# A change to a kernel

A Trainium2 kernel in raw Bass for eight cores. Each change is traced through the code before it is run; then its result is given, and at the end why.

## The inputs

From the reference program:

~~~python
kernel_name = 'mk_seq_preln_d1_jaxref_1024_0b9fb0'
def setup_inputs(seed: int = 0):
    np.random.seed(seed)
    _w = jnp.asarray
    def _L0_attn_setup():
        import jax, jax.numpy as jnp
        import numpy as np
        D_MODEL = 1024
        NUM_HEADS = 16
        HEAD_DIM = D_MODEL // NUM_HEADS
        BATCH = 4
        SEQ = 2048
        def circulant(x, c, b):
            d = c.shape[0]
            y = jnp.fft.irfft(jnp.fft.rfft(x, axis=-1) * jnp.fft.rfft(c), n=d, axis=-1)
            return y + b
        key = jax.random.key(seed)
        ks = jax.random.split(key, 9)
        scale = 1.0 / np.sqrt(D_MODEL)
        inp = {'x': jax.random.normal(ks[0], (BATCH, SEQ, D_MODEL), dtype=jnp.float32), 'wq_c': jax.random.normal(ks[1], (D_MODEL,), dtype=jnp.float32) * scale, 'wq_b': jnp.zeros((D_MODEL,), dtype=jnp.float32), 'wk_c': jax.random.normal(ks[2], (D_MODEL,), dtype=jnp.float32) * scale, 'wk_b': jnp.zeros((D_MODEL,), dtype=jnp.float32), 'wv_c': jax.random.normal(ks[3], (D_MODEL,), dtype=jnp.float32) * scale, 'wv_b': jnp.zeros((D_MODEL,), dtype=jnp.float32), 'wo_c': jax.random.normal(ks[4], (D_MODEL,), dtype=jnp.float32) * scale, 'wo_b': jnp.zeros((D_MODEL,), dtype=jnp.float32)}
        return inp
    _L0_attn_in = _L0_attn_setup()
    def _L0_ffn_setup():
        import jax, jax.numpy as jnp
        import numpy as np
        B, S, D = (1, 2048, 1024)
        E, K, F = (8, 2, 1408)
        NS = 2
        SCALE = 2.5
        def _swiglu_mlp(x, wg, wu, wd):
            return jax.nn.silu(x @ wg) * (x @ wu) @ wd
        key = jax.random.key(seed)
        ks = jax.random.split(key, 8)
        s = 0.02
        return {'hidden_states': jax.random.normal(ks[0], (B, S, D), jnp.float32), 'gate_w': jax.random.normal(ks[1], (E, D), jnp.float32) * s, 'w_gate': jax.random.normal(ks[2], (E, D, F), jnp.float32) * s, 'w_up': jax.random.normal(ks[3], (E, D, F), jnp.float32) * s, 'w_down': jax.random.normal(ks[4], (E, F, D), jnp.float32) * s, 'sw_gate': jax.random.normal(ks[5], (D, F * NS), jnp.float32) * s, 'sw_up': jax.random.normal(ks[6], (D, F * NS), jnp.float32) * s, 'sw_down': jax.random.normal(ks[7], (F * NS, D), jnp.float32) * s}
    _L0_ffn_in = _L0_ffn_setup()
    _d = {
        "L0_attn_x": _L0_attn_in["x"],
        "L0_attn_wq_c": _L0_attn_in["wq_c"],
        "L0_attn_wq_b": _L0_attn_in["wq_b"],
        "L0_attn_wk_c": _L0_attn_in["wk_c"],
        "L0_attn_wk_b": _L0_attn_in["wk_b"],
        "L0_attn_wv_c": _L0_attn_in["wv_c"],
        "L0_attn_wv_b": _L0_attn_in["wv_b"],
        "L0_attn_wo_c": _L0_attn_in["wo_c"],
        "L0_attn_wo_b": _L0_attn_in["wo_b"],
        "L0_ffn_gate_w": _L0_ffn_in["gate_w"],
        "L0_ffn_w_gate": _L0_ffn_in["w_gate"],
        "L0_ffn_w_up": _L0_ffn_in["w_up"],
        "L0_ffn_w_down": _L0_ffn_in["w_down"],
        "L0_ffn_sw_gate": _L0_ffn_in["sw_gate"],
        "L0_ffn_sw_up": _L0_ffn_in["sw_up"],
        "L0_ffn_sw_down": _L0_ffn_in["sw_down"],
    }
    _x0 = _d["L0_attn_x"]
    _d["L0_attn_x"] = jax.random.normal(jax.random.fold_in(jax.random.key(seed), 1), (4, 4096, 1024), dtype=_x0.dtype)
    del _x0
    return _d
~~~

## The kernel

This version passes the check below. Parts that the changes do not touch are left out, as marked.

~~~python
import numpy as np
from contextlib import ExitStack
import concourse.bass as bass
import concourse.mybir as mybir
from concourse.bass_utils import run_bass_kernel_spmd
F32 = mybir.dt.float32
BF16 = mybir.dt.bfloat16
I32 = mybir.dt.int32
AF = mybir.ActivationFunctionType
ALU = mybir.AluOpType
AX = mybir.AxisListType
SEQ, OWN, D = 4096, 2048, 1024
NDT = 8
NH, HD, NPAIR = 16, 64, 8
NTF, NTO = 32, 16
NCH = 4
NKC = 8
E, F, FS = 8, 1408, 2816
EPS = 1e-5
NFT, NFS = 11, 22
BLK = 256
NBLK = OWN * 2 // BLK + E - 1
NSLOT = NBLK * BLK
NPR = (NFT + 1) // 2
NPC = 2 * NDT + NFT
UA, UR = 0, 2 * NFS
UB = UR + NPR * NBLK
DA, DR = 0, 16
DB = DR + 4 * NBLK
SPC = 32
SPP = SPC * NCH
NSTEP = SPP * NPAIR
NPT = 6
NQK = NCH + NKC
NJOB = NQK + 8
NGRP = NJOB // 2
GRP_STEPS, GRP_WORK = 12, 11
def group_slots(q):
    return 2 * NDT if 2 * q < NQK else 8 * NDT
def slots_at(u):
    q, i = u // GRP_STEPS, u % GRP_STEPS
    if q >= NGRP or i >= GRP_WORK:
        return q, range(0)
    n, f = group_slots(q) // 2, (GRP_WORK + 1) // 2
    lo, hi = (0, f) if i < f else (f, GRP_WORK)
    w = [4 if (u - i + k) % SPC == 1 else 1 for k in range(lo, hi)]
    done = (0 if i < f else n)
    return q, range(done + n * sum(w[:i - lo]) // sum(w), done + n * sum(w[:i - lo + 1]) // sum(w))
def jobs_at(u):
    q, i = u // GRP_STEPS, u % GRP_STEPS
    return (2 * q, 2 * q + 1) if q < NGRP and i == GRP_WORK - 1 else ()
def oproj_job(T, dh):
    c = T // 4
    return (0, 12, 24, 32)[c] + 2 * (T % 4) + dh
def transpose_job(T):
    c = T // 4
    return (8, 20, 40, 44)[c] + T % 4
def oproj_through(at):
    return max(0, min(64, (64 * (at - 13) + 17) // 18))
def build_program():
    nc = bass.Bass("TRN2", target_bir_lowering=False)
    xf = nc.dram_tensor("xf", [SEQ, D], F32, kind="ExternalInput").ap()
    cq = nc.dram_tensor("cq", [NPAIR, 128, NDT, 128], F32, kind="ExternalInput").ap()
    ck = nc.dram_tensor("ck", [NPAIR, 128, NDT, 128], F32, kind="ExternalInput").ap()
    cv = nc.dram_tensor("cv", [NPAIR, 128, NDT, 128], F32, kind="ExternalInput").ap()
    co = nc.dram_tensor("co", [D, D], F32, kind="ExternalInput").ap()
    bT = nc.dram_tensor("bT", [128, 4 * NDT], F32, kind="ExternalInput").ap()
    bvR = nc.dram_tensor("bvR", [128, D], F32, kind="ExternalInput").ap()
    boR = nc.dram_tensor("boR", [128, D], F32, kind="ExternalInput").ap()
    gwT = nc.dram_tensor("gwT", [D, E], F32, kind="ExternalInput").ap()
    wg = nc.dram_tensor("wg", [E, D, F], F32, kind="ExternalInput").ap()
    wu = nc.dram_tensor("wu", [E, D, F], F32, kind="ExternalInput").ap()
    wd = nc.dram_tensor("wd", [E, F, D], F32, kind="ExternalInput").ap()
    sgu = nc.dram_tensor("sgu", [NFT, 128, 2, NDT, 256], F32, kind="ExternalInput").ap()
    swd = nc.dram_tensor("swd", [2, 128, NFS, 512], F32, kind="ExternalInput").ap()
    out = nc.dram_tensor("out", [OWN, D], F32, kind="ExternalOutput").ap()
    x1s = nc.dram_tensor("x1s", [NTO, 128, D], F32, kind="Internal").ap()
    wgb = nc.dram_tensor("wgb", [E * 128, NDT * F], BF16, kind="Internal").ap()
    wub = nc.dram_tensor("wub", [E * 128, NDT * F], BF16, kind="Internal").ap()
    wdb = nc.dram_tensor("wdb", [E * 128, NFT * D], BF16, kind="Internal").ap()
    xsd = nc.dram_tensor("xsd", [NSLOT, D], BF16, kind="Internal").ap()
    ysd = nc.dram_tensor("ysd", [NSLOT, D], BF16, kind="Internal").ap()
    xr = xf.rearrange("(t p) d -> t p d", p=128)
    outr = out.rearrange("(t p) d -> t p d", p=128)
    with ExitStack() as ctx:
        En = ctx.enter_context
        def sem(name):
            return En(nc.semaphore(name))
        consts = En(nc.sbuf_tensor("consts", [128, 8], F32))
        C_EPS = consts[:, 0:1]
        C_NHALF = consts[:, 1:2]
        identB = En(nc.sbuf_tensor("identB", [128, 128], BF16))
        umat = En(nc.sbuf_tensor("umat", [128, 128], BF16))
        ones = En(nc.sbuf_tensor("ones", [128, 128], BF16))
        biasT = En(nc.sbuf_tensor("biasT", [128, 4 * NDT], F32))
        bv_sb = En(nc.sbuf_tensor("bv_sb", [128, D], F32))
        gw_sb = En(nc.sbuf_tensor("gw_sb", [128, NDT, E], BF16))
        m_ssq = En(nc.sbuf_tensor("m_ssq", [128, NTF], F32))
        m_rstd = En(nc.sbuf_tensor("m_rstd", [128, NTF], F32))
        bst = En(nc.sbuf_tensor("bst", [128, NTF, 12], F32))
        m_mv = En(nc.sbuf_tensor("m_mv", [128, NTF, 2], F32))
        m_negms = En(nc.sbuf_tensor("m_negms", [128, NTF], F32))
        gs_sb = En(nc.sbuf_tensor("gs_sb", [128, 2, 512], BF16))
        tab = En(nc.sbuf_tensor("tab", [128, 441], F32))
# ... lines 105 to 109 left out
        widx = En(nc.sbuf_tensor("widx", [128, NBLK], I32))
        sloti = En(nc.sbuf_tensor("sloti", [128, 2, NTO], I32))
        rt_w1 = En(nc.sbuf_tensor("rt_w1", [128, NTO], F32))
        rt_w2 = En(nc.sbuf_tensor("rt_w2", [128, NTO], F32))
        def at(name, shape, dtype, offset):
            return nc.alloc_sbuf_tensor_at(name, shape, dtype, offset=offset)
        OUT_AT, XN_AT, S2_AT, TOP_AT = 28640, 61408, 126944, 212960
        outT = at("outT", [128, NPAIR, OWN], BF16, OUT_AT)
# ... lines 118 to 122 left out
        with ExitStack() as c1:
            cc = c1.enter_context
            psT = [cc(nc.psum_tensor(f"psT{i}", [128, D], BF16)) for i in range(2)]
        with ExitStack() as c2:
# ... lines 127 to 133 left out
            PT = at("PT", [128, NPT, 1024], BF16, S2_AT + 61440)
            osb = at("osb", [128, 2, 1024], F32, S2_AT + 73728)
            invl = at("invl", [128, 2, 512], F32, S2_AT + 81920)
            psS = [cc(nc.psum_tensor(f"psS{i}", [128, 1024], F32)) for i in range(2)]
            psO = cc(nc.psum_tensor("psO", [128, 1024], F32))
            psP = [cc(nc.psum_tensor(f"psP{i}", [128, 512], F32)) for i in range(2)]
        xn2T = at("xn2T", [128, NDT, OWN], BF16, OUT_AT)
        xn2n = at("xn2n", [128, NTO, D], BF16, XN_AT)
        co_sb = at("co_sb", [128, NDT, D], BF16, XN_AT + 32768)
        xo = [at("xo0", [128, 4, D], F32, XN_AT + 49152), at("xo1", [128, 4, D], F32, TOP_AT)]
        E_AT = XN_AT
# ... lines 145 to 149 left out
        SET_AT = [XN_AT + 32768, XN_AT + 32768 + 67584]
# ... lines 151 to 153 left out
        WS_AT = [S2_AT, SET_AT[1]]
        wS = [[at(f"wS{h}{i}", [128, 2, NDT, 256], BF16, WS_AT[h] + 8192 * i) for i in range(2)] for h in range(2)]
        WD_AT = [[SET_AT[0], S2_AT + 61440], [SET_AT[0], SET_AT[0] + 22528]]
# ... lines 157 to 162 left out
        C_AT = SET_AT[0] + 45056
# ... lines 164 to 166 left out
        R_AT = SET_AT[0] + 22528
# ... lines 168 to 184 left out
        with ExitStack() as c5:
            cc = c5.enter_context
            psGU = [cc(nc.psum_tensor(f"psGU{i}", [128, 512], F32)) for i in range(4)]
            psD = [cc(nc.psum_tensor(f"psD{i}", [128, 512], F32)) for i in range(2)]
            psX = [cc(nc.psum_tensor(f"psX{i}", [128, 512], F32)) for i in range(2)]
        psXb = [psX[i][:].bitcast(BF16) for i in range(2)]
        s_init = sem("init")
        s_const = sem("const")
        s_bias, s_gw, s_bv = sem("bias"), sem("gw"), sem("bv")
        s_xA = [sem(f"xA{i}") for i in range(8)]
        s_bn, s_mv, s_astat, s_neg = sem("bn"), sem("mv"), sem("astat"), sem("neg")
        s_xn, s_xnTp, s_xnTe = sem("xn"), sem("xnTp"), sem("xnTe")
        s_qk0, s_v0, s_qk0E, s_v0E = sem("qk0"), sem("v0"), sem("qk0E"), sem("v0E")
        s_wq = [sem(f"wq{i}") for i in range(2)]
        s_wk = [sem(f"wk{i}") for i in range(2)]
        s_wv = [sem(f"wv{i}") for i in range(2)]
        s_proj, s_projE = sem("proj"), sem("projE")
        s_qk, s_exp, s_pv = sem("qk"), sem("exp"), sem("pv")
        s_pvH, s_projH = sem("pvH"), sem("projH")
        s_cpA, s_cpB, s_rec, s_norm = sem("cpA"), sem("cpB"), sem("rec"), sem("norm")
        s_wo, s_bo, s_stg, s_z, s_tab = sem("wo"), sem("bo"), sem("stg"), sem("z"), sem("tab")
        s_xo = [sem(f"xo{i}") for i in range(2)]
        s_xb, s_job, s_jobE = sem("xb"), sem("job"), sem("jobE")
        s_x1st = [sem(f"x1st{i}") for i in range(2)]
        s_bn2, s_mv2, s_rs2, s_neg2, s_xn2 = sem("bn2"), sem("mv2"), sem("rs2"), sem("neg2"), sem("xn2")
        s_lg, s_rt, s_art, s_rk, s_M = sem("lg"), sem("rt"), sem("art"), sem("rk"), sem("M")
        s_slot, s_widx, s_sc = sem("slot"), sem("widx"), sem("sc")
        s_wS = [sem(f"wS{i}") for i in range(2)]
        s_wdS = [sem(f"wdS{i}") for i in range(2)]
        s_wgR = [sem(f"wgR{i}") for i in range(2)]
        s_wuR = [sem(f"wuR{i}") for i in range(2)]
        s_wdR = [sem(f"wdR{i}") for i in range(2)]
# ... lines 217 to 230 left out
        N_NORM = 2 * NCH * NPAIR
        def ws_level(h, q):
            return 16 * (q // 2 + 1 + h * (6 - q % 2))
        def sync_program(sp):
            for t in range(NTF):
                if t >= 8:
                    sp.wait_ge(s_xn, t - 7)
                sp.dma_start(out=xst[:, t % 8, :], in_=xr[t]).then_inc(s_xA[t % 8], 16)
            sp.wait_ge(s_proj, NJOB)
            sp.wait_ge(s_tab, 2)
            sp.dma_start(out=xsd.rearrange("(n p) d -> p n d", p=128),
                         in_=zt[:].rearrange("p (o d) -> p o d", o=1).broadcast_to([128, 2 * NBLK, D])
                         ).then_inc(s_z, 16)
            def load_xo(c):
                sp.dma_start(out=xo[c % 2][:],
                             in_=xr[4 * c:4 * c + 4].rearrange("t p d -> p t d")).then_inc(s_xo[c % 2], 16)
            sp.wait_ge(s_proj, NJOB * (NPAIR - 1))
            sp.wait_ge(s_z, 16)
            load_xo(0)
            load_xo(1)
            for T in range(NTO):
                c = T // 4
                if T % 4 == 0 and c in (1, 2):
                    sp.wait_ge(s_x1st[(c - 1) % 2], 64)
                    sp.wait_ge(s_xn2, 4 * c)
                    load_xo(c + 1)
                sp.wait_ge(s_jobE, oproj_job(T, 1) + 1)
                sp.dma_start(out=x1s[T], in_=xo[c % 2][:, T % 4, :]).then_inc(s_x1st[c % 2], 16)
            sp.wait_ge(s_x1st[0], 128)
            sp.wait_ge(s_x1st[1], 128)
            sp.wait_ge(s_xn2, NTO)
            def load_x1a(d):
                sp.dma_start(out=x1a[d % 8],
                             in_=x1s[d % 8, :, (d // 8) * 512:(d // 8 + 1) * 512]).then_inc(s_x1aL[d % 8], 16)
            def load_xs(j):
                sp.dma_start(out=xsN[j % 2][:],
                             in_=xsd[BLK * j:BLK * (j + 1), :].rearrange("(s p) d -> p s d", p=128)
                             ).then_inc(s_xs[j % 2], 16)
# ... lines 269 to 296 left out
            def load_ob(T):
                sp.dma_start(out=obuf[:, T % 3, :], in_=x1s[T]).then_inc(s_obL[T % 3], 16)
# ... lines 299 to 314 left out
        def gpsimd_program(gp):
            def load_pair(p):
                b = p % 2
                gp.dma_start(out=ckp[b][:], in_=ck[p]).then_inc(s_wk[b], 16)
                gp.dma_start(out=cvp[b][:], in_=cv[p]).then_inc(s_wv[b], 16)
                gp.dma_start(out=cqp[b][:], in_=cq[p]).then_inc(s_wq[b], 16)
# ... lines 321 to 350 left out
            def stage(i):
                e, t = i // NPC, i % NPC
                rows = slice(128 * e, 128 * (e + 1))
                if t < 2 * NDT:
                    m, t = t // NDT, t % NDT
                    gp.dma_start(out=(wgb, wub)[m][rows, t * F:(t + 1) * F],
                                 in_=(wg, wu)[m][e, 128 * t:128 * (t + 1), :]).then_inc(s_stg, 16)
                else:
                    t -= 2 * NDT
                    gp.dma_start(out=wdb[rows, t * D:(t + 1) * D],
                                 in_=wd[e, 128 * t:128 * (t + 1), :]).then_inc(s_stg, 16)
# ... lines 362 to 364 left out
            for u in range(0, SPP * (NPAIR - 1), 4):
# ... lines 366 to 371 left out
                if u % SPP == 0 and p < NPAIR:
                    if p > 2:
                        gp.wait_ge(s_proj, NJOB * (p - 2))
                    load_pair(p)
                till = NPC * E * (u + 4) // (SPP * (NPAIR - 1))
# ... lines 377 to 379 left out
            def load_ws(h, q):
                gp.dma_start(out=wS[h][q % 2][:], in_=sgu[q]).then_inc(s_wS[q % 2], 16)
            def load_wdS(h, dh):
                gp.dma_start(out=wdS[h][dh][:], in_=swd[dh]).then_inc(s_wdS[dh], 16)
            def load_wd1(i):
                dh, f = i // 4, slice((0, 6, 11, 17)[i % 4], (6, 11, 17, 22)[i % 4])
                gp.dma_start(out=wdS[1][dh][:, f, :], in_=swd[dh, :, f, :]).then_inc(s_wdS[dh], 16)
            gp.wait_ge(s_proj, NJOB * (NPAIR - 1))
            gp.wait_ge(s_projE, NJOB * (NPAIR - 1))
            gp.dma_start(out=bv_sb[:], in_=boR).then_inc(s_bo, 16)
            gp.dma_start(out=co_sb[:], in_=co.rearrange("(t p) n -> p t n", p=128)).then_inc(s_wo, 16)
            gp.wait_ge(s_pv, SPP * (NPAIR - 1))
            load_ws(0, 0)
            load_ws(0, 1)
# ... lines 394 to 400 left out
            def scatter(i):
                T, k = i // 2, i % 2
                gp.indirect_dma_start(out=xsd[:, :],
                                      out_offset=bass.IndirectOffsetOnAxis(ap=sloti[:, k, T:T + 1], axis=0),
                                      in_=xn2n[:, T, :], in_offset=None).then_inc(s_sc, 16)
            for q in range(2, NFT):
                gp.wait_ge(s_gu, 2 * (UA + 4 * (q - 1)))
                load_ws(0, q)
                if q == 3:
                    gp.wait_ge(s_job, oproj_job(NTO - 1, 1) + 1)
                    gp.wait_ge(s_x1st[0], 128)
                    gp.wait_ge(s_xn2, 12)
                    load_wdS(0, 0)
                if q == 4:
                    gp.wait_ge(s_norm, N_NORM)
                    load_wdS(0, 1)
                if q == 5:
# ... lines 418 to 423 left out
            def gather_w(dst, src, j):
                return gp.indirect_dma_start(out=dst[:], out_offset=None, in_=src[:, :],
                                             in_offset=bass.IndirectOffsetOnAxis(ap=widx[:, j:j + 1], axis=0))
# ... lines 427 to 453 left out
            for q in range(2, NFT):
                gp.wait_ge(s_gu, 2 * (UB + 4 * (q - 1)))
                load_ws(1, q)
                for n in range(2 * (q - 2), min(NTO, 2 * (q - 1))):
                    T = (n + 8) % NTO
# ... lines 459 to 468 left out
        def tensor_program(pe):
# ... lines 470 to 507 left out
            def project(p, q, m):
                n, b = group_slots(q), p % 2
                ph, i = 2 * m // n, m % (n // 2)
                if m == 0 and q == 0:
                    pe.wait_ge(s_wq[b], 16 * (p // 2 + 1))
                    pe.wait_ge(s_wk[b], 16 * (p // 2 + 1))
                    pe.wait_ge(s_wv[b], 16 * (p // 2 + 1))
                if m == 0 and (p > 1 or q):
                    pe.wait_ge(s_projE, NJOB * (p - 1) + 2 * q)
                if m == n // 2:
                    pe.wait_ge(s_projH, NGRP * (p - 1) + q + 1)
                for half in ((0, 1), (1, 0))[ph]:
                    o, j = 64 * half, 2 * q + (half ^ ph)
                    rows, pj = slice(o, o + 64), psP[half ^ ph]
                    if j < NQK:
                        w, t, dt = (cqp[b], j, i) if j < NCH else (ckp[b], j - NCH, i)
                        mm = pe.matmul(pj[:], w[rows, dt, :], xnT[rows, dt, t * 512:(t + 1) * 512],
                                       start=(ph == 0 and dt == 0), stop=(ph == 1 and dt == NDT - 1),
                                       tile_position=(o, 0))
                    else:
                        k, dt = i // NDT, i % NDT
                        kt = 4 * (j - NQK) + k
                        mm = pe.matmul(pj[:, k * 128:(k + 1) * 128], xnT[rows, dt, kt * 128:(kt + 1) * 128],
                                       cvp[b][rows, dt, :], start=(ph == 0 and i == 0),
                                       stop=(ph == 1 and i == n // 2 - 1), tile_position=(o, 0))
                    if m == n - 1:
                        mm.then_inc(s_proj, 1)
                if m == n // 2 - 1:
                    mm.then_inc(s_projH, 1)
            def scores(g):
# ... lines 538 to 542 left out
                elif u == 0:
                    pe.wait_ge(s_projE, NJOB * p)
                if g >= 2:
                    pe.wait_ge(s_exp, g - 1)
                for h in range(2):
                    rows = slice(64 * h, 64 * (h + 1))
                    mm = pe.matmul(psS[g % 2][:, h * 512:(h + 1) * 512],
                                   KTp[b][rows, kt * 128:(kt + 1) * 128],
                                   QTp[b][rows, c * 512:(c + 1) * 512],
                                   start=True, stop=True, tile_position=(64 * h, 0))
                mm.then_inc(s_qk, 1)
            def values(g, second):
                k, kt, b = g // SPC, g % SPC, (g // SPP) % 2
                if not second:
                    pe.wait_ge(s_exp, g + 1)
                    if kt == 0 and k:
                        pe.wait_ge(s_cpA, k)
                        pe.wait_ge(s_cpB, k)
                else:
                    pe.wait_ge(s_pvH, g + 1)
                for half in ((1, 0) if second else (0, 1)):
                    head = (half + second + kt) % 2
                    rows, o = slice(64 * half, 64 * half + 64), 512 * head
                    mm = pe.matmul(psO[:, o:o + 512], Vp[b][rows, kt, 64 * head:64 * head + 128],
                                   PT[rows, g % NPT, o:o + 512], start=(kt == 0 and not second),
                                   stop=(kt == SPC - 1 and second), tile_position=(64 * half, 0))
                mm.then_inc(s_pv if second else s_pvH, 1)
            def oproj(c, m):
                T, dh, dt = 4 * c + m // 16, m // 8 % 2, m % 8
                n = oproj_job(T, dh)
                if m == 0:
                    pe.wait_ge(s_norm, 2 * (NCH * (NPAIR - 1) + c + 1))
                    pe.wait_ge(s_wo, 16)
                if dt == 0:
                    if n < 2:
                        pe.wait_ge(s_projE, NJOB * (NPAIR - 1))
                    else:
                        pe.wait_ge(s_jobE, n - 1)
                mm = pe.matmul(psX[n % 2][:], outT[:, dt, T * 128:(T + 1) * 128],
                               co_sb[:, dt, dh * 512:(dh + 1) * 512],
                               start=(dt == 0), stop=(dt == NDT - 1))
                if dt == NDT - 1:
                    mm.then_inc(s_job, 1)
            def turn(T):
                n = transpose_job(T)
                pe.wait_ge(s_xn2, T + 1)
                pe.wait_ge(s_jobE, n - 1)
                for dt in range(NDT):
                    mm = pe.transpose(psXb[n % 2][:, dt * 128:(dt + 1) * 128],
                                      xn2n[:, T, dt * 128:(dt + 1) * 128], identB[:])
                mm.then_inc(s_job, 1)
            scores(0)
            scores(1)
            for g in range(NSTEP):
                p, u = g // SPP, g % SPP
                q, slots = slots_at(u)
                first = g % SPC == 1
                if g and not first:
                    values(g - 1, False)
                if g + 2 < NSTEP:
                    scores(g + 2)
                if first:
                    if p + 1 < NPAIR:
                        for m in slots[:-1]:
                            project(p + 1, q, m)
                    values(g - 1, False)
                    if p + 1 < NPAIR:
                        for m in slots[-1:]:
                            project(p + 1, q, m)
                if p + 1 < NPAIR:
                    for m in (() if first else slots):
                        project(p + 1, q, m)
                if g:
                    values(g - 1, True)
                if p + 1 == NPAIR:
                    k, at = u // SPC, u % SPC
                    if k >= 2 and at in (8, 10, 12, 13):
                        turn(4 * (k - 2) + (8, 10, 12, 13).index(at))
                    if k >= 1:
                        for m in range(oproj_through(at - 1), oproj_through(at)):
                            oproj(k - 1, m)
            values(NSTEP - 1, False)
            values(NSTEP - 1, True)
            def shared_unit(h, i):
                u, ft, ch = (UA, UB)[h] + i, i // 2, 2 * h + i % 2
                q, col = ft // 2, (ft % 2) * 128
                pg, pu = psGU[(2 * u) % 4], psGU[(2 * u + 1) % 4]
                if i % 4 == 0:
                    pe.wait_ge(s_wS[q % 2], ws_level(h, q))
                if u >= 2:
                    pe.wait_ge(s_silu, u - 1)
                for dt in range(NDT):
                    mm = pe.matmul(pg[:], wS[h][q % 2][:, 0, dt, col:col + 128],
                                   xn2T[:, dt, ch * 512:(ch + 1) * 512],
                                   start=(dt == 0), stop=(dt == NDT - 1))
                mm.then_inc(s_gu, 1)
                if u >= 2:
                    pe.wait_ge(s_prod, u - 1)
                for dt in range(NDT):
                    mm = pe.matmul(pu[:], wS[h][q % 2][:, 1, dt, col:col + 128],
                                   xn2T[:, dt, ch * 512:(ch + 1) * 512],
                                   start=(dt == 0), stop=(dt == NDT - 1))
                mm.then_inc(s_gu, 1)
            def shared_down(h, d, T, dh):
                n = (DA, DB)[h] + d
                if d == 0:
                    pe.wait_ge(s_prod, (UA, UB)[h] + 2 * NFS)
                if h and d < 2:
                    pe.wait_ge(s_ydE, 4 * NBLK - 1 + d)
                elif h or d >= 2:
                    pe.wait_ge(s_dnE, 16 * h + d - 1)
                pe.wait_ge(s_wdS[dh], 16 + 64 * h)
                for ft in range(NFS):
                    mm = pe.matmul(psD[n % 2][:], prodS[h][:, ft, T * 128:(T + 1) * 128],
                                   wdS[h][dh][:, ft, :], start=(ft == 0), stop=(ft == NFS - 1))
                mm.then_inc(s_dn, 1)
            def turn_slots(j):
                pe.wait_ge(s_xs[j % 2], 16 * (j // 2 + 1))
                for s in range(2):
                    if j:
                        pe.wait_ge(s_xsE, 2 * j - 1 + s)
                    for dt in range(NDT):
                        mm = pe.transpose(psXb[s][:, dt * 128:(dt + 1) * 128],
                                          xsN[j % 2][:, s, dt * 128:(dt + 1) * 128], identB[:])
                    mm.then_inc(s_xsP, 1)
            def routed_unit(j, i):
# ... lines 669 to 681 left out
                pe.wait_ge(s_prod, u - 1)
                for ft in range(2 * i, min(NFT, 2 * i + 2)):
                    for dt in range(NDT):
                        mm = pe.matmul(pu[:, (ft % 2) * BLK:(ft % 2 + 1) * BLK],
# ... lines 686 to 688 left out
            def routed_down(j):
# ... lines 690 to 692 left out
                for s in range(2):
                    for dh in range(2):
                        n = DR + 4 * j + 2 * s + dh
                        if n < DR + 2:
                            pe.wait_ge(s_dnE, n - 1)
                        else:
                            pe.wait_ge(s_ydE, n - DR - 1)
                        for ft in range(NFT):
                            mm = pe.matmul(psD[n % 2][:], prodR[b][:, ft, s * 128:(s + 1) * 128],
                                           wdR[b][:, ft * D + dh * 512:ft * D + (dh + 1) * 512],
                                           start=(ft == 0), stop=(ft == NFT - 1))
                        mm.then_inc(s_dn, 1)
            pe.wait_ge(s_exp, NSTEP)
            pe.wait_ge(s_jobE, 24)
            for i in range(2 * NFS):
                shared_unit(0, i)
                if i == 3:
                    for m in range(64):
                        oproj(3, m)
                if i == 9:
                    for T in range(8, NTO):
                        turn(T)
                if i == 11:
                    pe.wait_ge(s_jobE, 48)
                    pe.wait_ge(s_gw, 16)
                    for T in range(NTO):
                        for dt in range(NDT):
                            mm = pe.matmul(psX[0][:, T * E:(T + 1) * E], xn2T[:, dt, T * 128:(T + 1) * 128],
                                           gw_sb[:, dt, :], start=(dt == 0), stop=(dt == NDT - 1))
                    mm.then_inc(s_lg, 1)
                if i == 15:
                    pe.wait_ge(s_M, 1)
                    mask = rt_M[:].rearrange("p t e -> p (t e)")
                    pe.matmul(psX[0][:, 0:NTO * E], ones[:], mask, start=True, stop=True)
                    pe.matmul(psX[1][:, 0:NTO * E], umat[:], mask, start=True, stop=False)
                    for T in range(NTO - 1):
                        mm = pe.matmul(psX[1][:, (T + 1) * E:NTO * E], ones[:],
                                       rt_M[:, T:T + 1, :].broadcast_to([128, NTO - 1 - T, E]),
                                       start=False, stop=(T == NTO - 2))
# ... lines 732 to 734 left out
            for d in range(16):
                if d < 2:
                    pe.wait_ge(s_cpA, NCH * NPAIR)
                    pe.wait_ge(s_cpB, NCH * NPAIR)
                shared_down(0, d, d % 8, d // 8)
            for j in range(NBLK):
# ... lines 741 to 749 left out
        def scalar_program(act):
            act.wait_ge(s_init, 1)
            for t in range(NTF + 4):
# ... lines 753 to 765 left out
                if t >= 7 and t % 4 == 3:
                    n = (t - 7) // 4
                    if n == 0:
                        act.wait_ge(s_bias, 16)
                    i = n + min(n, NCH)
                    act.wait_ge(s_qk0, i + 1)
                    act.activation(KTp[0][:, n * 512:(n + 1) * 512], psP[i % 2][:], AF.Identity,
                                   bias=biasT[:, NDT:NDT + 1]).then_inc(s_qk0E, 1)
                if t >= 8 and t % 4 == 0 and t // 4 - 2 < NCH:
                    n = t // 4 - 2
                    act.wait_ge(s_qk0, 2 * n + 2)
                    act.activation(QTp[0][:, n * 512:(n + 1) * 512], psP[(2 * n + 1) % 2][:], AF.Identity,
                                   bias=biasT[:, 0:1]).then_inc(s_qk0E, 1)
            def rstd2(c):
                act.wait_ge(s_mv2, 4 * c + 4)
                act.activation(m_ssq[:, 4 * c:4 * c + 4], m_mv[:, 4 * c:4 * c + 4, 1], AF.Ln,
                               bias=C_EPS).then_inc(s_rs2, 1)
                act.wait_ge(s_rs2, 2 * c + 1)
                act.activation(m_rstd[:, 4 * c:4 * c + 4], m_ssq[:, 4 * c:4 * c + 4], AF.Exp,
                               scale=-0.5).then_inc(s_rs2, 1)
            for g in range(NSTEP):
                act.wait_ge(s_qk, g + 1)
                if g >= NPT:
                    act.wait_ge(s_pv, g - NPT + 1)
                act.activation(PT[:, g % NPT, :], psS[g % 2][:], AF.Exp, bias=-12.0,
                               scale=0.125).then_inc(s_exp, 1)
                if g >= NSTEP - SPP:
                    k, at = g % SPP // SPC, g % SPC
                    if k >= 2 and at == 4:
                        rstd2(k - 2)
            rstd2(2)
            def silu(u, w):
                act.wait_ge(s_gu, 2 * u + 1)
                if u >= 2:
                    act.wait_ge(s_prod, u - 1)
                act.activation(gs_sb[:, u % 2, 0:w], psGU[(2 * u) % 4][:, 0:w], AF.Silu).then_inc(s_silu, 1)
            for i in range(2 * NFS):
                silu(UA + i, 512)
                if i == 5:
                    rstd2(3)
                if i == 13:
                    act.wait_ge(s_rt, 15)
                    act.activation(rt_d[:], rt_d[:], AF.Exp).then_inc(s_art, 1)
                    act.activation(rt_e2[:], rt_e2[:], AF.Exp).then_inc(s_art, 1)
            for j in range(NBLK):
                for i in range(NPR):
                    silu(UR + NPR * j + i, BLK * min(2, NFT - 2 * i))
                for s in range(2):
                    if j == 0 and s == 0:
                        for r in range(4, 8):
                            act.wait_ge(s_x1aS[r], 32)
                    if j:
                        act.wait_ge(s_ys[s], 16 * j)
                    for dh in range(2):
                        n = DR + 4 * j + 2 * s + dh
                        act.wait_ge(s_dn, n + 1)
# ... lines 822 to 825 left out
        def vector_program(dve):
            def stats(t):
                dve.wait_ge(s_xA[t % 8], 16 * (t // 8 + 1))
                dve.bn_stats(bst[:, t, 0:6], xst[:, t % 8, 0:512])
                dve.bn_stats(bst[:, t, 6:12], xst[:, t % 8, 512:1024]).then_inc(s_bn, 1)
            def v_out(b, p, kt, pv):
                v = Vp[b][:, kt:kt + 4, :].rearrange("p k (a b) -> p k a b", b=64)[:, :, 0:3:2, :]
                y, bb = bass.broadcast_tensor_aps(
                    pv.rearrange("p (k a b) -> p k a b", k=4, b=64),
                    bv_sb[:, p * 128:(p + 1) * 128].rearrange("p (k a b) -> p k a b", k=1, b=64))
                return dve.tensor_tensor(v, y, bb, ALU.add)
# ... lines 837 to 860 left out
            def project_out(p, j):
                b, pj = p % 2, psP[j % 2]
                dve.wait_ge(s_proj, NJOB * (p - 1) + j // 2 * 2 + 2)
                if j < NCH:
                    if j == 0 and p >= 2:
                        dve.wait_ge(s_qk, SPP * (p - 1))
                    dve.tensor_scalar(QTp[b][:, j * 512:(j + 1) * 512], pj[:],
                                      biasT[:, p:p + 1], None, ALU.add).then_inc(s_projE, 1)
                elif j < NQK:
                    n = j - NCH
                    dve.tensor_scalar(KTp[b][:, n * 512:(n + 1) * 512], pj[:],
                                      biasT[:, NDT + p:NDT + p + 1], None, ALU.add).then_inc(s_projE, 1)
                else:
                    kt = 4 * (j - NQK)
                    if j == NQK and p >= 2:
                        dve.wait_ge(s_pv, SPP * (p - 1))
                    v_out(b, p, kt, pj[:]).then_inc(s_projE, 1)
            def copy_out(k):
                if k >= 2:
                    dve.wait_ge(s_norm, 2 * (k - 1))
                dve.wait_ge(s_pv, SPC * (k + 1))
                dve.tensor_copy(osb[:, k % 2, 0:512], psO[:, 0:512]).then_inc(s_cpA, 1)
                dve.tensor_copy(osb[:, k % 2, 512:1024], psO[:, 512:1024]).then_inc(s_cpB, 1)
            def invert(k, h, i):
                o, d = slice(64 * h, 64 * h + 64), slice(64 - 64 * h, 128 - 64 * h)
                if k >= 2:
                    dve.wait_ge(s_norm, 2 * (k - 1))
                dve.wait_ge(s_cpB if h else s_cpA, k + 1)
                dve.reciprocal(invl[o, k % 2, 128 * i:128 * (i + 1)],
                               osb[d, k % 2, h * 512 + 128 * i:h * 512 + 128 * (i + 1)]).then_inc(s_rec, 1)
            def normalize(k, h):
                o, q = slice(64 * h, 64 * h + 64), slice((k % NCH) * 512, (k % NCH + 1) * 512)
                dve.wait_ge(s_rec, 8 * k + 4 * h + 4)
                dve.tensor_tensor(outT[o, k // NCH, q], osb[o, k % 2, h * 512:(h + 1) * 512],
                                  invl[o, k % 2, :], ALU.mult).then_inc(s_norm, 1)
            def oproj_out(T, dh):
                n, c = oproj_job(T, dh), T // 4
                xt = xo[c % 2][:, T % 4, dh * 512:(dh + 1) * 512]
                if dh == 0:
                    dve.wait_ge(s_xb, T + 1)
                dve.wait_ge(s_job, n + 1)
                dve.tensor_tensor(xt, xt, psX[n % 2][:], ALU.add).then_inc(s_jobE, 1)
                dve.wait_ge(s_jobE, n + 1)
                dve.bn_stats(bst[:, T, 6 * dh:6 * dh + 6], xt).then_inc(s_bn2, 1)
                if dh:
                    dve.wait_ge(s_bn2, 2 * T + 2)
                    dve.bn_aggr(m_mv[:, T, :], bst[:, T, :]).then_inc(s_mv2, 1)
            def norm2(T):
                c = T // 4
                if T % 4 == 0:
                    f = slice(4 * c, 4 * c + 4)
                    dve.wait_ge(s_rs2, 2 * c + 2)
                    dve.scalar_tensor_tensor(m_negms[:, f], m_mv[:, f, 0], -1.0, m_rstd[:, f],
                                             ALU.mult, ALU.mult).then_inc(s_neg2, 1)
                    dve.wait_ge(s_neg2, c + 1)
                dve.tensor_scalar(xn2n[:, T, :], xo[c % 2][:, T % 4, :], m_rstd[:, T:T + 1],
                                  m_negms[:, T:T + 1], ALU.mult, ALU.add).then_inc(s_xn2, 1)
            def turn_out(T):
                n = transpose_job(T)
                dve.wait_ge(s_job, n + 1)
                dve.tensor_copy(xn2T[:, :, T * 128:(T + 1) * 128],
                                psXb[n % 2].rearrange("p (dt c2) -> p dt c2", c2=128)).then_inc(s_jobE, 1)
            def shared_prod(h, i):
                u, ft, cols = (UA, UB)[h] + i, i // 2, slice((i % 2) * 512, (i % 2 + 1) * 512)
                dve.wait_ge(s_gu, 2 * u + 2)
                dve.wait_ge(s_silu, u + 1)
                dve.tensor_tensor(prodS[h][:, ft, cols], psGU[(2 * u + 1) % 4][:], gs_sb[:, u % 2, :],
                                  ALU.mult).then_inc(s_prod, 1)
            def routed_prod(j, i):
                u, w = UR + NPR * j + i, BLK * min(2, NFT - 2 * i)
                if i == 0 and j == 1:
                    for r in range(4, 8):
                        dve.wait_ge(s_x1aS[r], 32)
                if i == 0 and j >= 2:
                    dve.wait_ge(s_dn, DR + 4 * (j - 1))
                dve.wait_ge(s_gu, 2 * u + 2)
                dve.wait_ge(s_silu, u + 1)
                p2 = prodR[j % 2][:].rearrange("p f s -> p (f s)")
                dve.tensor_tensor(p2[:, 512 * i:512 * i + w], psGU[(2 * u + 1) % 4][:, 0:w],
                                  gs_sb[:, u % 2, 0:w], ALU.mult).then_inc(s_prod, 1)
            def turn_slots_out(j):
                for s in range(2):
                    if j >= 2 and s == 0:
                        dve.wait_ge(s_gu, 2 * (UR + NPR * (j - 1)))
                    dve.wait_ge(s_xsP, 2 * j + s + 1)
                    dve.tensor_copy(xsT[j % 2][:, :, s * 128:(s + 1) * 128],
                                    psXb[s].rearrange("p (dt c2) -> p dt c2", c2=128)).then_inc(s_xsE, 1)
            def combine(n):
                T = (n + 8) % NTO
# ... lines 950 to 961 left out
            def per_tile(v):
                return v.rearrange("p (t o) -> p t o", o=1).broadcast_to([128, NTO, E])
            def route_top2():
                dve.wait_ge(s_tab, 2)
                dve.wait_ge(s_x1st[0], 128)
                dve.wait_ge(s_lg, 1)
                dve.tensor_copy(rt_lg[:].rearrange("p t e -> p (t e)"), psX[0][:, 0:NTO * E]).then_inc(s_rt, 1)
                dve.wait_ge(s_rt, 1)
                dve.reduce_max(rt_m1[:], rt_lg[:], axis=AX.X).then_inc(s_rt, 1)
# ... lines 971 to 995 left out
                dve.wait_ge(s_rt, 14)
                dve.tensor_scalar(t_low, t_low, 0.0, None, ALU.is_gt).then_inc(s_rt, 1)
            def route_slots():
                dve.wait_ge(s_rk, 1)
# ... lines 1000 to 1012 left out
                dve.tensor_tensor(rt_be[:], rt_bb[:], rt_nb[:], ALU.add).then_inc(s_rt, 1)
                dve.tensor_scalar(rt_off[:], rt_bb[:], float(BLK), None, ALU.mult).then_inc(s_rt, 1)
                dve.wait_ge(s_rt, 22)
                dve.tensor_tensor(rt_sl[:], psX[1][:, 0:NTO * E].rearrange("p (t e) -> p t e", e=E),
# ... lines 1017 to 1031 left out
                dve.wait_ge(s_rt, 29)
                dve.tensor_scalar(rt_eb[:], rt_eb[:], float(E - 1), 128.0, ALU.min, ALU.mult).then_inc(s_rt, 1)
                dve.wait_ge(s_rt, 30)
                dve.tensor_scalar(widx[:], rt_eb[:], t_pcol, None, ALU.add).then_inc(s_widx, 1)
                dve.wait_ge(s_art, 2)
                dve.reduce_sum(rt_z[:], rt_d[:], axis=AX.X).then_inc(s_rt, 1)
                dve.wait_ge(s_rt, 31)
                dve.scalar_tensor_tensor(rt_w1[:], rt_z[:], 1e-20, rt_e2[:], ALU.mult,
                                         ALU.add).then_inc(s_rt, 1)
                dve.wait_ge(s_rt, 32)
                dve.tensor_scalar(rt_w1[:], rt_w1[:], 1.0, None, ALU.add).then_inc(s_rt, 1)
                dve.wait_ge(s_rt, 33)
                dve.reciprocal(rt_w1[:], rt_w1[:]).then_inc(s_rt, 1)
                dve.wait_ge(s_rt, 34)
                dve.tensor_scalar(rt_w1[:], rt_w1[:], 2.5, None, ALU.mult).then_inc(s_rt, 1)
                dve.wait_ge(s_rt, 35)
                dve.tensor_tensor(rt_w2[:], rt_e2[:], rt_w1[:], ALU.mult).then_inc(s_rt, 1)
                dve.wait_ge(s_rt, 36)
            dve.wait_ge(s_bias, 16)
            dve.wait_ge(s_const, 3)
            for g in range(NSTEP + 16):
                p, u, k, at = g // SPP, g % SPP, g // SPC - 1, g % SPC
                if k >= 0 and at == 0:
                    copy_out(k)
                if p + 1 < NPAIR:
                    for j in jobs_at(u):
                        project_out(p + 1, j)
                if k >= 0 and 2 <= at < 10:
                    invert(k, (at - 2) // 4, (at - 2) % 4)
                if k >= 0 and at in (7, 11):
                    normalize(k, 0 if at == 7 else 1)
                if NSTEP - SPP <= g < NSTEP:
                    c = u // SPC
                    if c >= 2 and at in (5, 6, 7, 9):
                        norm2(4 * (c - 2) + (5, 6, 7, 9).index(at))
                    if c >= 2 and at in (8, 10, 12, 13):
                        turn_out(4 * (c - 2) + (8, 10, 12, 13).index(at))
                    if c >= 1:
                        for m in range(oproj_through(at - 1) // 8, oproj_through(at) // 8):
                            oproj_out(4 * (c - 1) + m // 2, m % 2)
                if g >= NSTEP:
                    if at == 4:
                        shared_prod(0, 0)
                    if at == 9:
                        shared_prod(0, 1)
                    if at in (11, 12, 13, 14):
                        norm2(8 + at - 11)
                    if at == 12:
                        shared_prod(0, 2)
                    if at == 14:
                        shared_prod(0, 3)
            for T in range(12, NTO):
                oproj_out(T, 0)
                oproj_out(T, 1)
            for i in range(4, 2 * NFS):
                shared_prod(0, i)
                if i == 5:
                    for T in range(12, NTO):
                        norm2(T)
                if i == 9:
                    for T in range(8, NTO):
                        turn_out(T)
                if i == 11:
                    route_top2()
# ... lines 1096 to 1125 left out
def _circulant(c):
    c = np.asarray(c, np.float32)
    idx = (np.arange(D)[None, :] - np.arange(D)[:, None]) % D
    return np.ascontiguousarray(c[idx])
def _pairs(w):
    return np.ascontiguousarray(w.reshape(NDT, 128, NPAIR, 128).transpose(2, 1, 0, 3))
def _biasT(b):
    return np.ascontiguousarray(np.asarray(b, np.float32).reshape(NDT, 128).T)
# ... lines 1134 to 1160 left out
    for core in range(8):
# ... lines 1162 to 1169 left out
def kernel(**inputs):
    nc = build_program()
    in_maps = make_inputs(inputs)
    res = run_bass_kernel_spmd(nc, in_maps, core_ids=list(range(8)))
    y = np.empty((4, SEQ, D), np.float32)
    for core in range(8):
        b, h = core // 2, core % 2
        y[b, h * OWN:(h + 1) * OWN] = res.results[core]["out"]
    return y
~~~

## The check

Each version is built for the chip and then run in the instruction-level simulator with its race detector on. The run must end, and the outputs must be finite and agree with the reference within bounds. A version can fail by a data race, a semaphore race, a deadlock, NaN or inf, wrong values, a read of memory that it has not written, or a refusal by the build. The simulator fills memory that was never written with NaN and refuses most reads of bytes that still belong to an earlier tile.

## Change 1, to the kernel above

~~~diff
--- before.py
+++ after.py
@@ -50,13 +50,21 @@
     q, i = u // GRP_STEPS, u % GRP_STEPS
     return (2 * q, 2 * q + 1) if q < NGRP and i == GRP_WORK - 1 else ()
 def oproj_job(T, dh):
-    c = T // 4
-    return (0, 12, 24, 32)[c] + 2 * (T % 4) + dh
+    return 2 * T + dh + (8 if T >= 8 else 0)
 def transpose_job(T):
-    c = T // 4
-    return (8, 20, 40, 44)[c] + T % 4
-def oproj_through(at):
-    return max(0, min(64, (64 * (at - 13) + 17) // 18))
+    return 16 + T if T < 8 else 32 + T
+OPJ_AT, TURN_AT = SPC + 12, 3 * SPC + 12
+def oproj_slots(u):
+    w = u - OPJ_AT
+    if not 0 <= w < 64:
+        return 0, ()
+    i = w % 8
+    return w // 8, range(2 * i, 2 * i + 2) if i < 4 else range(*((8, 11), (11, 14), (14, 16), (0, 0))[i - 4])
+def turn_at(u):
+    w = u - TURN_AT
+    if w < 8:
+        return w // 2 if w >= 0 and w % 2 == 0 else None
+    return 4 + (w - 9) // 2 if w < 17 and w % 2 else None
 def build_program():
     nc = bass.Bass("TRN2", target_bir_lowering=False)
     xf = nc.dram_tensor("xf", [SEQ, D], F32, kind="ExternalInput").ap()
@@ -201,6 +209,7 @@
         s_proj, s_projE = sem("proj"), sem("projE")
         s_qk, s_exp, s_pv = sem("qk"), sem("exp"), sem("pv")
         s_pvH, s_projH = sem("pvH"), sem("projH")
+        s_opH = sem("opH")
         s_cpA, s_cpB, s_rec, s_norm = sem("cpA"), sem("cpB"), sem("rec"), sem("norm")
         s_wo, s_bo, s_stg, s_z, s_tab = sem("wo"), sem("bo"), sem("stg"), sem("z"), sem("tab")
         s_xo = [sem(f"xo{i}") for i in range(2)]
@@ -567,6 +576,26 @@
                                    PT[rows, g % NPT, o:o + 512], start=(kt == 0 and not second),
                                    stop=(kt == SPC - 1 and second), tile_position=(64 * half, 0))
                 mm.then_inc(s_pv if second else s_pvH, 1)
+            def oproj_pair(T, m):
+                ph, dt = m // 8, m % 8
+                if m == 0 and T % 4 == 0:
+                    pe.wait_ge(s_norm, 2 * (NCH * (NPAIR - 1) + T // 4 + 1))
+                    pe.wait_ge(s_wo, 16)
+                if m == 0 and T:
+                    pe.wait_ge(s_jobE, 2 * T)
+                elif m == 0:
+                    pe.wait_ge(s_projE, NJOB * (NPAIR - 1))
+                if m == 8:
+                    pe.wait_ge(s_opH, T + 1)
+                for half in ((0, 1), (1, 0))[ph]:
+                    dh, rows = half ^ ph, slice(64 * half, 64 * half + 64)
+                    mm = pe.matmul(psX[dh][:], outT[rows, dt, T * 128:(T + 1) * 128],
+                                   co_sb[rows, dt, dh * 512:(dh + 1) * 512],
+                                   start=(m == 0), stop=(m == 15), tile_position=(64 * half, 0))
+                    if m == 15:
+                        mm.then_inc(s_job, 1)
+                if m == 7:
+                    mm.then_inc(s_opH, 1)
             def oproj(c, m):
                 T, dh, dt = 4 * c + m // 16, m // 8 % 2, m % 8
                 n = oproj_job(T, dh)
@@ -574,10 +603,7 @@
                     pe.wait_ge(s_norm, 2 * (NCH * (NPAIR - 1) + c + 1))
                     pe.wait_ge(s_wo, 16)
                 if dt == 0:
-                    if n < 2:
-                        pe.wait_ge(s_projE, NJOB * (NPAIR - 1))
-                    else:
-                        pe.wait_ge(s_jobE, n - 1)
+                    pe.wait_ge(s_jobE, n - 1)
                 mm = pe.matmul(psX[n % 2][:], outT[:, dt, T * 128:(T + 1) * 128],
                                co_sb[:, dt, dh * 512:(dh + 1) * 512],
                                start=(dt == 0), stop=(dt == NDT - 1))
@@ -612,21 +638,22 @@
                 if p + 1 < NPAIR:
                     for m in (() if first else slots):
                         project(p + 1, q, m)
+                else:
+                    T, slots = oproj_slots(u)
+                    for m in slots:
+                        oproj_pair(T, m)
                 if g:
                     values(g - 1, True)
-                if p + 1 == NPAIR:
-                    k, at = u // SPC, u % SPC
-                    if k >= 2 and at in (8, 10, 12, 13):
-                        turn(4 * (k - 2) + (8, 10, 12, 13).index(at))
-                    if k >= 1:
-                        for m in range(oproj_through(at - 1), oproj_through(at)):
-                            oproj(k - 1, m)
+                if p + 1 == NPAIR and turn_at(u) is not None:
+                    turn(turn_at(u))
             values(NSTEP - 1, False)
             values(NSTEP - 1, True)
             def shared_unit(h, i):
                 u, ft, ch = (UA, UB)[h] + i, i // 2, 2 * h + i % 2
                 q, col = ft // 2, (ft % 2) * 128
                 pg, pu = psGU[(2 * u) % 4], psGU[(2 * u + 1) % 4]
+                if h == 0 and i < 2:
+                    pe.wait_ge(s_jobE, 24)
                 if i % 4 == 0:
                     pe.wait_ge(s_wS[q % 2], ws_level(h, q))
                 if u >= 2:
@@ -703,7 +730,8 @@
                                            start=(ft == 0), stop=(ft == NFT - 1))
                         mm.then_inc(s_dn, 1)
             pe.wait_ge(s_exp, NSTEP)
-            pe.wait_ge(s_jobE, 24)
+            for m in range(64):
+                oproj(2, m)
             for i in range(2 * NFS):
                 shared_unit(0, i)
                 if i == 3:
@@ -789,10 +817,8 @@
                     act.wait_ge(s_pv, g - NPT + 1)
                 act.activation(PT[:, g % NPT, :], psS[g % 2][:], AF.Exp, bias=-12.0,
                                scale=0.125).then_inc(s_exp, 1)
-                if g >= NSTEP - SPP:
-                    k, at = g % SPP // SPC, g % SPC
-                    if k >= 2 and at == 4:
-                        rstd2(k - 2)
+                if g - (NSTEP - SPP) in (OPJ_AT + 36, OPJ_AT + 68):
+                    rstd2((g - (NSTEP - SPP) - OPJ_AT) // 36 - 1)
             rstd2(2)
             def silu(u, w):
                 act.wait_ge(s_gu, 2 * u + 1)
@@ -898,7 +924,7 @@
                 xt = xo[c % 2][:, T % 4, dh * 512:(dh + 1) * 512]
                 if dh == 0:
                     dve.wait_ge(s_xb, T + 1)
-                dve.wait_ge(s_job, n + 1)
+                dve.wait_ge(s_job, 2 * T + 2 if T < 8 else n + 1)
                 dve.tensor_tensor(xt, xt, psX[n % 2][:], ALU.add).then_inc(s_jobE, 1)
                 dve.wait_ge(s_jobE, n + 1)
                 dve.bn_stats(bst[:, T, 6 * dh:6 * dh + 6], xt).then_inc(s_bn2, 1)
@@ -1049,7 +1075,7 @@
                 dve.wait_ge(s_rt, 36)
             dve.wait_ge(s_bias, 16)
             dve.wait_ge(s_const, 3)
-            for g in range(NSTEP + 16):
+            for g in range(NSTEP):
                 p, u, k, at = g // SPP, g % SPP, g // SPC - 1, g % SPC
                 if k >= 0 and at == 0:
                     copy_out(k)
@@ -1060,26 +1086,31 @@
                     invert(k, (at - 2) // 4, (at - 2) % 4)
                 if k >= 0 and at in (7, 11):
                     normalize(k, 0 if at == 7 else 1)
-                if NSTEP - SPP <= g < NSTEP:
-                    c = u // SPC
-                    if c >= 2 and at in (5, 6, 7, 9):
-                        norm2(4 * (c - 2) + (5, 6, 7, 9).index(at))
-                    if c >= 2 and at in (8, 10, 12, 13):
-                        turn_out(4 * (c - 2) + (8, 10, 12, 13).index(at))
-                    if c >= 1:
-                        for m in range(oproj_through(at - 1) // 8, oproj_through(at) // 8):
-                            oproj_out(4 * (c - 1) + m // 2, m % 2)
-                if g >= NSTEP:
-                    if at == 4:
-                        shared_prod(0, 0)
-                    if at == 9:
-                        shared_prod(0, 1)
-                    if at in (11, 12, 13, 14):
-                        norm2(8 + at - 11)
-                    if at == 12:
-                        shared_prod(0, 2)
-                    if at == 14:
-                        shared_prod(0, 3)
+                if p + 1 == NPAIR:
+                    w = u - OPJ_AT
+                    if 0 <= w < 64 and w % 8 == 6:
+                        oproj_out(w // 8, 0)
+                        oproj_out(w // 8, 1)
+                    for c in range(2):
+                        if 0 <= w - 38 - 32 * c < 4:
+                            norm2(4 * c + w - 38 - 32 * c)
+                    if turn_at(u) is not None:
+                        turn_out(turn_at(u))
+            last = NCH * NPAIR - 1
+            copy_out(last)
+            for i in range(8):
+                invert(last, i // 4, i % 4)
+                oproj_out(8 + i // 2, i % 2)
+            normalize(last, 0)
+            normalize(last, 1)
+            shared_prod(0, 0)
+            shared_prod(0, 1)
+            norm2(8)
+            norm2(9)
+            shared_prod(0, 2)
+            norm2(10)
+            norm2(11)
+            shared_prod(0, 3)
             for T in range(12, NTO):
                 oproj_out(T, 0)
                 oproj_out(T, 1)
~~~

### Trace

1. The diff in order.
 - `oproj_job`, `transpose_job`: new job numbers on `s_job`/`s_jobE`, with psX bank by parity.
 - `OPJ_AT` = 44, `TURN_AT` = 108, `oproj_slots`, `turn_at`: a schedule over u in 0..127 of the last pair.
 - `s_opH`: new semaphore.
 - `oproj_pair`: half-row matmuls into psX[0], psX[1] from outT and co_sb.
 - `oproj`: the `n < 2` branch is gone.
 - PE loop: pairs and turns replace the old calls; `shared_unit` gains the `s_jobE` 24 wait; `oproj(2, m)` runs after the loop.
 - ACT: new trigger and argument for `rstd2` (m_ssq, m_rstd, `s_rs2`).
 - DVE: `oproj_out` waits 2T+2 for T < 8; the loop stops at NSTEP; norm2, turn_out and oproj_out move; a straight tail is added.

2. Job numbers. Output jobs for T 0..7 are 0..15, transposes 0..7 are 16..23, T 8..15 give 24..39, and transposes 8..15 give 32+T = 40..47. That is 48 jobs without gaps, which matches `pe.wait_ge(s_jobE, 48)` and the wait of 24 for the first eight transposes. PE issues pairs for u 44..107, turns 0..3 at u 108, 110, 112, 114 and turns 4..7 at 117, 119, 121, 123, then `oproj(2)`, `oproj(3)` at i == 3, and turns 8..15 at i == 9. Issue order equals number order.

3. Do two row tiles meet in one bank in `oproj_pair`? Phase 0: half 0 writes psX[0], half 1 writes psX[1]. Phase 1 exchanges them, after `pe.wait_ge(s_opH, T + 1)`. The increment sits on the last matmul of m = 7, and the Trainium skill's TensorE page states that matmuls complete in program order. Slots per T are 0-1, 2-3, 4-5, 6-7, 8-10, 11-13, 14-15, none: sixteen, with `start` on m == 0 and `stop` on m == 15 in each bank. Each bank sums 8 dt × 2 halves, the whole contraction. No meeting is possible.

4. Are the banks free before reuse? For T = 0 psX takes over psP's banks, and the wait `s_projE >= NJOB * (NPAIR - 1)` covers their last readers. For T = 1, m = 0 waits `s_jobE` 2, so both reads of T = 0 are finished; for T = 7 it is 14. DVE waits `s_job` 2T+2, so both halves are complete before either read. turn(0), n = 16, waits 15, so job 14 in psX[0] is read; n = 17 waits 16. `oproj(2)` starts at n = 24 with wait 23. These hold.

5. Is outT ready? T = 0 at u = 44 waits `s_norm` 2*(28+1) = 58; DVE gives the second normalize of that chunk at u = 43. T = 4 at u = 76 waits 60, given at u = 75. xn2T shares OUT_AT with outT, and turn_out(T) writes columns 128T.. that oproj T read earlier on PE; normalize of chunks 2 and 3 writes columns from 1024 up. Disjoint.

6. Deadlock. DVE at u = 50 waits job 2, which PE issues at u = 50 (m 14, 15). `rstd2` after exp 80 needs `s_mv2` 4 from oproj_out(3) at u = 74; PE by then needs only earlier exps. In the tail, `copy_out(31)` needs `s_pv` 1024, issued before `oproj(2)`. oproj T = 9, n = 26, waits 25, given by oproj_out(8, 0) after the first invert. norm2(8) needs `s_rs2` 6 and `s_mv2` 12, after oproj_out(11, 1). Job 32 waits 31, reached before shared_prod(0, 0). `s_xb` increments are on lines left out; the reload of xo[0] needs `s_x1st[0]` 64 and `s_xn2` 4, both given in the loop. No cycle shows.

7. The ACT argument: `rstd2((g - (NSTEP - SPP) - OPJ_AT) // 36 - 1)`. At offset OPJ_AT+36 it is 36 // 36 - 1 = 0. At OPJ_AT+68 it is 68 // 36 - 1 = 1 - 1 = 0. So `rstd2(0)` runs twice and `rstd2(1)` never.

8. What follows? `s_rs2`: the first call leaves 2, the second leaves 4, so DVE's norm2(4) wait of 4 is met and nothing hangs; `rstd2(2)` then waits 5, met by its own Ln. In the second call the sequence is Ln into m_ssq[:, 0:4], then `act.wait_ge(s_rs2, 1)`, then Exp reading m_ssq[:, 0:4]. The count is already 2, so the wait passes without that Ln having finished. Can queue order close this? ScalarE issues in FIFO order, but the Trainium skill's VectorE page says that a same-engine read after write is not safe without a semaphore and names a ScalarE accumulator output reread stale. The wait was the only thing ordering the two, and it no longer does.

9. Does the second call collide with DVE too? norm2(0..3) read m_rstd[:, 0:4] at u 82..85. oproj_out(5) at u = 90 follows on DVE, PE waits `s_jobE` 12 at u = 92, and ACT at u = 112 waits on a later `s_qk`. That overwrite is ordered.

10. Values. m_rstd[:, 4:8] keeps what the opening phase wrote; its writer is mainly on lines left out. If it is the rstd of the same rows of x, it lies close to that of x1, because attention averaged over 4096 keys adds only a few hundredths; norm2(4..7) would then be finite and off by about a tenth of a percent. The repeated Ln rewrites the same numbers. A value failure is therefore doubtful, while the unordered pair stands on every schedule.

11. Weighing. Schedule, banks and job counts close. The integer division makes `rstd2(0)` run twice, and its second Exp reads m_ssq with no effective wait on its Ln. The race detector should report that pair first; the stale rstd of tiles 4..7 is a second, numerically faint fault. The forecast is a data race.

Verdict before the run: it fails with a data race (chance of passing: 8 in 100).

### Result

The version failed with a data race.

~~~text
RaceCondition: Single-core race (core 0)
READ(m_ssq) without proper synchronization with prior op WRITE(m_ssq) which is Activation instruction #1120, but this READ is only synchronized with Activation instructions through #1117.
Prior Instruction I-27935 : ACT Activation out=[dt.float32@m_ssq_set:[[32, 128], [1, 4]]] in=[dt.float32@m_mv_set+1:[[64, 128], [2, 4]], dt.float32@consts_set:[[8, 128], [1, 1]], 1, 0] func=ActivationFunctionType.Ln  update:S[rs2]++1
Current Instruction I-27937 : ACT Activation out=[dt.float32@m_rstd_set:[[32, 128], [1, 4]]] in=[dt.float32@m_ssq_set:[[32, 128], [1, 4]], 0, -0.5, 0] func=ActivationFunctionType.Exp  update:S[rs2]++1
~~~

## Trying a fix

Steps 7 and 8 found this fault. READ(m_ssq) is I-27937, the Exp of the second `rstd2(0)`; WRITE(m_ssq) is its own Ln, I-27935 (Activation #1120), while the effective wait reaches only #1117. The repair must make offset OPJ_AT + 68 yield 1 and keep 0 at OPJ_AT + 36; the divisor 32 does both.

~~~diff
--- before.py
+++ after.py
@@ -819,5 +819,5 @@
                                scale=0.125).then_inc(s_exp, 1)
                 if g - (NSTEP - SPP) in (OPJ_AT + 36, OPJ_AT + 68):
-                    rstd2((g - (NSTEP - SPP) - OPJ_AT) // 36 - 1)
+                    rstd2((g - (NSTEP - SPP) - OPJ_AT) // 32 - 1)
             rstd2(2)
             def silu(u, w):
~~~

36 // 32 - 1 is 0 and 68 // 32 - 1 is 1, so `rstd2(1)` waits `s_mv2` 8 and `s_rs2` 3, which only its own Ln can supply. `oproj_out(7, 1)` gives the eighth `s_mv2` at u = 106, before exp 112, and norm2(4) waits at u = 114, so no deadlock shows. The main risk is a hidden fault in the moved schedule or the left-out `s_xb` lines; the printed counts and bank handovers close. Chance of passing: 88 in 100.

The patched version passed the check.

The pass confirms that the repaired index closes the reported race and that the moved schedule runs to its end with agreeing outputs; the patched version was not run on a chip. The patch cures the fault: each call has its own index, and its inner wait again orders Ln before Exp. It adds no wait and gives up nothing of the change. No other printed place needs the same mend.

## Why change 1 failed

The deciding rule comes from the message: a read must be ordered after the write it reads, by a wait that cannot pass before that write has finished, by a chain of waits that leads back to it, or by an explicit drain. The Trainium skill's VectorE page supports it, saying that program order does not make a same-engine read after a write safe. Before the change, `rstd2(k - 2)` gave each call its own c, so every threshold was new.

For this pair on a chip (not run), the repeated Ln would likely rewrite equal bytes. But `m_rstd[:, 4:8]` is not recomputed after the attention, so tiles 4..7 are normalized with a stale factor: harm.

The trace in hindsight. Step 7 decided it, and step 8 followed it to the reported pair.

The deciding steps 2, 3, 5, 7 and 8 hold: jobs 0..47, the eight matmul pairs per phase, `s_norm` 58 and 60 and the `s_rs2` counts recount correctly.

The second fault, stale `m_rstd` for T 4..7, is absent from the patched version, since `rstd2(1)` runs there. Its size, "about a tenth of a percent", was a guess resting partly on left-out lines, and no run measured it. The pass supports the closings of steps 3 to 6 in the simulator only.

To carry over. When a call's index is computed from trigger offsets, evaluate it at every trigger; a repeated index makes a cumulative semaphore threshold already met, so the wait inside no longer orders its own producer and consumer.
